# A change to a kernel

A Trainium2 kernel in raw Bass. Each change is traced through the code before it is run; then its result is given, and at the end why.

## The inputs

From the reference program:

~~~python
kernel_name = 'mk_prb_d2_jaxref_r8_d96c57'
~~~

The reference program's inputs, by name, type and shape:

~~~text
L0_attn_x: float32 [4, 1024, 128]
L0_attn_W_qkv: float32 [128, 384]
L0_attn_W_o: float32 [128, 128]
L0_ffn_wqkv: float32 [2, 128, 1536]
L0_ffn_q_scale: float32 [2, 64]
L0_ffn_k_scale: float32 [2, 64]
L0_ffn_wo: float32 [2, 512, 128]
L0_ffn_ln_g: float32 [2, 128]
L0_ffn_ln_b: float32 [2, 128]
L0_ffn_w1: float32 [2, 128, 682]
L0_ffn_b1: float32 [2, 682]
L0_ffn_w2: float32 [2, 341, 128]
L0_ffn_b2: float32 [2, 128]
L1_attn_Wq: float32 [128, 128]
L1_attn_Wk: float32 [128, 128]
L1_attn_Wv: float32 [128, 128]
L1_attn_Wo: float32 [128, 128]
L1_ffn_gate_w: float32 [8, 128]
L1_ffn_gate_b: float32 [8]
L1_ffn_w1: float32 [8, 128, 512]
L1_ffn_b1: float32 [8, 512]
L1_ffn_w2: float32 [8, 512, 128]
L1_ffn_b2: float32 [8, 128]
~~~

## The kernel

This version passes the check below. Parts that the changes do not touch are left out, as marked.

~~~python
import math
from contextlib import ExitStack
import numpy as np
import concourse.bass as bass
from concourse import mybir
F32 = mybir.dt.float32
BF16 = mybir.dt.bfloat16
U32 = mybir.dt.uint32
ALU = mybir.AluOpType
ACT = mybir.ActivationFunctionType
AX = mybir.AxisListType
B, T, D = 4, 1024, 128
NT = T // 128
# ... lines 14 to 16 left out
DEPTH, LH, LD = 2, 8, 64
INNER = LH * LD
WIN = 64
HID = int(D * 4 * 2 / 3)
# ... lines 21 to 26 left out
def constant_arrays():
    c = {}
    c["ident"] = np.eye(128, dtype=np.float32)
# ... lines 30 to 33 left out
    q = p % WIN
    allowed = (q <= j - 0) & (j <= q + WIN)
    window = np.where(allowed, 0.0, -BIG)
    first = np.where(allowed & ~((p < WIN) & (j < WIN)), 0.0, -BIG)
# ... lines 38 to 43 left out
    d = np.arange(D) % DH
    c["rope"] = np.stack([cos.T[d % half], sin.T[d % half] * np.where(d < half, -1.0, 1.0)[:, None]], axis=1).astype(np.float32)
    idx = np.arange(0, LD, 2, dtype=np.float32)
    inv = (np.float32(1.0) / np.float32(10000.0) ** (idx / np.float32(LD))).astype(np.float32)
# ... lines 48 to 50 left out
    base = ((idx + np.float32(0.4 * LD)) / np.float32(1.4 * LD)).astype(np.float32)
    power = ((t - T // 2) / np.float32(WIN // 2)).astype(np.float32)
    sc = base[None, :].astype(np.float64) ** power[:, None].astype(np.float64)
    sc = np.concatenate([sc, sc], -1)
    sign = np.where(np.arange(LD) < LD // 2, -1.0, 1.0)[None, :]
    tabs = np.stack([np.cos(fr) * sc * 8.0, np.sin(fr) * sc * sign * 8.0,
                     np.cos(fr) / sc, np.sin(fr) / sc * sign], axis=0)
    c["xpos"] = tabs.reshape(4, NT, 128, LD).transpose(2, 0, 1, 3).astype(np.float32).copy()
    return c
def build(nc, a, c, out):
    ctx = ExitStack()
    with ctx:
        taken = {}
        def sb(name, shape, dt=F32, where=ctx):
            taken[name] = taken.get(name, 0) + 1
            return where.enter_context(nc.sbuf_tensor(name if taken[name] == 1 else f"{name}_{taken[name]}", shape, dt))
        sems = {}
        def S(name):
            if name not in sems:
                sems[name] = ctx.enter_context(nc.semaphore(name))
            return sems[name]
        PS = ctx.enter_context(nc.psum_tensor("PS", [128, 8, 512], F32))
        parts_dram = nc.dram_tensor("parts_dram", (2, 128, 3, T), BF16, kind="Internal").ap()
        max_dram = nc.dram_tensor("max_dram", (HG, 3, GH * NT, 128), BF16, kind="Internal").ap()
        w_attn0 = sb("w_attn0", [128, 5, D])
        w_out0 = sb("w_out0", [128, D])
        w_attn1 = sb("w_attn1", [128, 5, D])
        w_out1 = sb("w_out1", [128, D])
        w_qkv = sb("w_qkv", [128, DEPTH, 3 * INNER])
        w_o = sb("w_o", [128, DEPTH, 4, D])
        w_up = sb("w_up", [128, DEPTH, 2 * HID])
        w_down = sb("w_down", [128, DEPTH, 3, D])
        b_up = sb("b_up", [128, DEPTH, 2, 3])
        b_down = sb("b_down", [128, DEPTH, D])
# ... lines 85 to 88 left out
        b_e2 = sb("b_e2", [NT * E, NT, D])
        ident = sb("ident", [128, 128])
# ... lines 91 to 96 left out
        xpos = sb("xpos", [128, DEPTH, 4, NT, LD])
        minus_half = sb("minus_half", [128, 2 * LH])
        tie = sb("tie", [128, E, E])
        x_tok = sb("x_tok", [128, NT, D])
        xs_tok = sb("xs_tok", [128, NT, D])
# ... lines 102 to 110 left out
        def end_phase():
            nc.all_engine_barrier()
            for s in sems.values():
                nc.gpsimd.sem_clear(s)
            nc.all_engine_barrier()
        with ExitStack() as tmp:
            windowf = sb("windowf", [128, 2, 128], F32, tmp)
            causalf = sb("causalf", [128, 2, 128], F32, tmp)
            xposf = sb("xposf", [128, 4, NT, LD], F32, tmp)
            scales = sb("scales", [128, DEPTH, 4, LD], F32, tmp)
            loads = [
                (w_attn0[:], a["w_attn0"]), (w_out0[:], a["w_out0"]), (w_attn1[:], a["w_attn1"]), (w_out1[:], a["w_out1"]),
                (w_qkv[:], a["w_qkv"]), (w_o[:], a["w_o"]), (w_up[:], a["w_up"]),
# ... lines 124 to 127 left out
                (ident[:], c["ident"]), (causalf[:], c["causal"]), (keep[:], c["keep"]), (windowf[:], c["window"]),
# ... lines 129 to 131 left out
            with nc.Block() as block:
# ... lines 133 to 146 left out
                def _(dve):
                    dve.wait_ge(S("weights_in"), 16 * len(loads))
                    dve.tensor_copy(identb[:], ident[:])
# ... lines 150 to 152 left out
                    for l in range(DEPTH):
                        for k in range(4):
                            dve.tensor_tensor(xpos[:, l, k], xposf[:, k], scales[:, l, k].unsqueeze(1).to_broadcast([128, NT, LD]), ALU.mult)
        end_phase()
        def layer_norm(block, x, dst, ready, tag, before_pow=None):
            @block.vector
            def _(dve):
# ... lines 160 to 167 left out
                dve.tensor_scalar(var_eps[:], mean_var[:, :, 1], 1e-5, None, ALU.add).then_inc(S(tag + "_var"), 1)
                dve.wait_ge(S(tag + "_rstd"), 1)
                for i in range(NT):
                    dve.tensor_scalar(dst[:, i, :], x[:, i, :], mean_var[:, i, 0:1], rstd[:, i:i + 1],
                                      ALU.subtract, ALU.mult).then_inc(S(tag + "_normed"), 1)
# ... lines 173 to 182 left out
        def shifted_evac(eng, copy, bank, half, sem):
            t0 = 512 * half
            copy(hT[0:64, t0:t0 + 512], PS[0:64, bank, :])
            n = 512 if half == 0 else 511
            return copy(hT[64:128, t0 + 1:t0 + 1 + n], PS[64:128, bank, 0:n])
        def act_copy(act):
            return lambda o, i: act.activation(o, i, ACT.Copy)
        def projections(block, w, xT, phi, Vst, r_q, r_k, scr, parts, Qs, Ks):
            @block.tensor
            def _(pe):
# ... lines 193 to 200 left out
                if phi:
                    pe.wait_ge(S("rotated"), 2)
                    pe.wait_ge(S("v_out"), 1)
                    for i in range(NT):
                        last = pe.transpose(PS[:, i // 4, 128 * (i % 4):128 * (i % 4) + 128], r_k[:, 128 * i:128 * i + 128], ident[:])
                    last.then_inc(S("k_turned"), 1)
            @block.vector
            def _(dve):
                link = chain(dve, S("proj_dve"))
                for n, r in enumerate((r_q, r_k)):
# ... lines 211 to 215 left out
                    if phi:
                        link(dve.tensor_tensor(r[:], scr[:, 0], scr[:, 1], ALU.add))
                        dve.tensor_scalar(scr[:, 0], r[:], 0.0, None, ALU.min).then_inc(S("phi_in"), 1)
                        dve.wait_ge(S("phi_out"), n + 1)
                        dve.scalar_tensor_tensor(r[:], r[:], 0.0, scr[:, 1], ALU.max, ALU.add).then_inc(S("rotated"), 1)
                    else:
                        dve.tensor_tensor(r[:], scr[:, 0], scr[:, 1], ALU.add).then_inc(S("rotated"), 1)
                    dve.wait_ge(S("rotated"), n + 1)
                    link(dve.tensor_copy(parts[:, n, 0], r[:]))
                    link(dve.tensor_tensor(scr[:, 0], r[:], parts[:, n, 0], ALU.subtract))
                    link(dve.tensor_copy(parts[:, n, 1], scr[:, 0]))
                    link(dve.tensor_tensor(scr[:, 1], scr[:, 0], parts[:, n, 1], ALU.subtract))
# ... lines 228 to 230 left out
            def _(act):
                if phi:
                    for n in range(2):
                        act.wait_ge(S("phi_in"), n + 1)
                        act.activation(scr[:, 1], scr[:, 0], ACT.Exp).then_inc(S("phi_out"), 1)
                act.wait_ge(S("proj_v"), 1)
                for j in range(2):
                    last = act.activation(Vst[:, 4 * j:4 * j + 4, :, 0:DH],
                                          PS[:, j, :].rearrange("p (i h d) -> p i h d", i=4, h=H), ACT.Copy)
# ... lines 240 to 260 left out
        def out_projection(pe_wait, block, y_tok, yT, w, dst, tag):
            @block.tensor
            def _(pe):
                pe_wait(pe)
                for i in range(NT):
                    last = pe.transpose(PS[:, i // 4, 128 * (i % 4):128 * (i % 4) + 128], y_tok[:, i, :], ident[:])
# ... lines 267 to 272 left out
            def _(act):
                act.wait_ge(S(tag + "_turned"), 1)
                for j in range(2):
                    act.activation(yT[:, 512 * j:512 * j + 512], PS[:, j, :], ACT.Copy).then_inc(S(tag + "_yT"), 1)
            @block.vector
            def _(dve):
                dve.wait_ge(S(tag + "_out"), 1)
                for j in range(2):
                    dve.tensor_tensor(dst[:, 4 * j:4 * j + 4, :], x_tok[:, 4 * j:4 * j + 4, :],
                                      PS[:, 2 + j, :].rearrange("p (i d) -> p i d", i=4), ALU.add)
        x_dram = a["x"].rearrange("b (i p) d -> b p i d", p=128)
        out_dram = out.rearrange("b (i p) d -> b p i d", p=128)
        with nc.Fori(0, B) as b:
            with nc.Block() as block:
# ... lines 287 to 289 left out
                layer_norm(block, x_tok, xs_tok, lambda dve: dve.wait_ge(S("x_in"), 16), "ln0")
                @block.tensor
                def _(pe):
                    for i in range(NT):
                        pe.wait_ge(S("ln0_normed"), i + 1)
                        last = pe.transpose(PS[:, i // 4, 128 * (i % 4):128 * (i % 4) + 128], xs_tok[:, i, :], ident[:])
# ... lines 296 to 298 left out
                def _(act):
                    for j in range(2):
                        act.wait_ge(S("xT_bank"), j + 1)
                        act.activation(xT[:, 512 * j:512 * j + 512], PS[:, j, :], ACT.Copy)
            end_phase()
            with ExitStack() as tmp:
                Vst = sb("Vst", [128, NT, H, SLOT], F32, tmp)
                y_tok = sb("y_tok", [128, NT, D], F32, tmp)
# ... lines 307 to 334 left out
                for m in range(N_UNITS + LEAD + 12):
# ... lines 336 to 343 left out
                    if GH <= n and n % GH == 0 and n // GH <= N_UNITS // GH:
                        order.append(("values", n // GH - 1))
# ... lines 346 to 349 left out
                with nc.Block() as block:
                    @block.tensor
                    def _(pe):
# ... lines 353 to 379 left out
                        def values(v):
                            g, k = divmod(v, len(blocks2))
                            i, lo, hi = blocks2[k]
                            pe.wait_ge(S("exp"), GH * (v + 1))
                            if k == 0 and g:
                                pe.wait_ge(S("O_copied"), g)
                            bank = lo // 512
                            for h in range(GH):
                                last = pe.matmul(PS[SLOT * h:SLOT * h + SLOT, 5 + bank, lo - 512 * bank:hi - 512 * bank],
                                                 Vst[:, i, GH * g + h, :], P[:, (GH * v + h) % NP, 0:hi - lo],
                                                 start=(i == 0), stop=(i == (3, NT - 1)[bank]))
                            last.then_inc(S("values"), 1)
                        def turn_max(g):
# ... lines 393 to 397 left out
                            pe.transpose(PS[0:GH * NT, 7, 0:128], mx[:, g % 2, :, :, 0], ident[:]).then_inc(S("m_turned"), 1)
                        def turn_out(g, j):
# ... lines 400 to 403 left out
                            for k in range(4):
                                i = 4 * j + k
                                last = pe.transpose(PS[:, 7, 128 * k:128 * k + 128], O[:, 128 * i:128 * i + 128], ident[:])
                            last.then_inc(S("O_turned"), 1)
                        for step, k in order:
                            if step == "max":
                                max_scores(k)
                            elif step == "key":
                                key_scores(k)
                            elif step == "values":
                                values(k)
                            elif step == "turn_max":
# ... lines 416 to 419 left out
                    def _(dve):
# ... lines 421 to 431 left out
                        def split(g):
# ... lines 433 to 438 left out
                            link(dve.tensor_tensor(mT2[:], mT[:], m_parts[:, 0], ALU.subtract))
                            link(dve.tensor_copy(m_parts[:, 1], mT2[:]))
                            link(dve.tensor_tensor(mT[:], mT2[:], m_parts[:, 1], ALU.subtract))
                            dve.tensor_copy(m_parts[:, 2], mT[:]).then_inc(S("m_parts"), 1)
                            dve.wait_ge(S("m_parts"), g + 1)
                        def normalise(g, j):
# ... lines 445 to 447 left out
                            dve.tensor_tensor(y_tok[:, 4 * j:4 * j + 4, 32 * g:32 * g + 32].rearrange("p i (h d) -> p i h d", h=GH),
                                              o[:, :, :, 0:DH], den[:].unsqueeze(3).to_broadcast([128, 4, GH, DH]), ALU.mult).then_inc(S("y"), 1)
                            dve.wait_ge(S("y"), 2 * g + j + 1)
                        for step, k in order:
# ... lines 452 to 455 left out
                            elif step == "turn_max":
                                split(k)
                            elif step == "turn_out":
                                normalise(*k)
                    @block.scalar
                    def _(act):
                        def copy_out(act, g):
                            act.wait_ge(S("values"), (g + 1) * len(blocks2))
                            if g:
                                act.wait_ge(S("O_turned"), 2 * g)
                            act.activation(O[:], PS[:, 5:7, :].rearrange("p a b -> p (a b)"), ACT.Copy).then_inc(S("O_copied"), 1)
                        for n in range(N_UNITS):
                            g, u = divmod(n, U)
                            i, lo, hi = blocks2[u // GH]
                            if u == 2 and g:
                                copy_out(act, g - 1)
                            act.wait_ge(S("key_scores"), n + 1)
                            if n >= NP:
                                act.wait_ge(S("values"), (n - NP) // GH + 1)
                            act.activation(P[:, n % NP, 0:hi - lo], PS[:, 3 + n % 2, 0:hi - lo], ACT.Exp,
                                           scale=1.0 / math.sqrt(DH)).then_inc(S("exp"), 1)
                        copy_out(act, HG - 1)
                    @block.gpsimd
                    def _(pool):
                        pool.memset(zero_rows[:], 0.0).then_inc(S("zero_rows"), 1)
                    @block.sync
                    def _(sp):
                        def stack(g):
                            if g >= 3:
                                sp.wait_ge(S("key_scores"), (g - 2) * U)
                            sp.dma_start(Qs[M_ROW:M_ROW + 3, g % 3], zero_rows[:]).then_inc(S(f"q_in{g}"), 16)
                            for k in range(6):
                                restack(sp, Qs[:, g % 3], 0, k, GH * g, GH, 0, T, S(f"q_in{g}"))
                                restack(sp, Ks[:, g % 3], 1, k, GH * g, GH, 0, T, S(f"k_in{g}"))
                        sp.wait_ge(S("zero_rows"), 1)
                        for g in range(3):
                            stack(g)
                        for g in range(HG):
                            sp.wait_ge(S("m_parts"), g + 1)
                            sp.dma_start(max_dram[g].rearrange("j r t -> r j t"), m_parts[:]).then_inc(S("m_out"), 16)
                            sp.wait_ge(S("m_out"), 16 * (g + 1))
                            sp.dma_start(Qs[M_ROW:M_ROW + 3, g % 3], max_dram[g].rearrange("j (h i) t -> j h (i t)", h=GH)).then_inc(S("m_in"), 16)
                            if g == 1:
                                stack(3)
                end_phase()
                with nc.Block() as block:
                    out_projection(lambda pe: None, block, y_tok, yT, w_out0, x_tok, "o0")
                end_phase()
            for l in range(DEPTH):
                with ExitStack() as tmp:
                    NV = 4
                    raw = sb("raw", [128, 2, 3, INNER], F32, tmp)
                    sq = sb("sq", [128, 2, INNER], F32, tmp)
                    ra = sb("ra", [128, 2, INNER], F32, tmp)
                    rb = sb("rb", [128, 2, INNER], F32, tmp)
                    ss = sb("ss", [128, 2, LH], F32, tmp)
                    nrm = sb("nrm", [128, 2, LH], F32, tmp)
                    qk = sb("qk", [128, 2, INNER], F32, tmp)
                    qT = sb("qT", [128, 2, 4, 128], F32, tmp)
# ... lines 515 to 529 stand in the diff
                        def _(pe):
                            for i in range(NT):
                                pe.transpose(PS[:, i // 4, 128 * (i % 4):128 * (i % 4) + 128], xs_tok[:, i, :], ident[:]).then_inc(S("h_turned"), 1)
                            def project(i):
                                if i == 0:
                                    pe.wait_ge(S("set"), 1)
                                    pe.wait_ge(S("hT"), 2)
                                else:
                                    pe.wait_ge(S("raw"), i)
                                for n in range(3):
                                    if n == 2 and i >= 4:
# ... lines 541 to 579 stand in the diff
                                        for g in range(2):
                                            last = pe.matmul(PS[64 * w:64 * w + 64, 5 + g, 128 * k:128 * k + 128],
                                                             qT[LD * g:LD * g + LD, i % 2, k, 64 * w:64 * w + 64],
                                                             kT[LD * g:LD * g + LD, k, 128 * i + 64 * w:128 * i + 64 * w + 128],
# ... lines 584 to 622 stand in the diff
                                act.wait_ge(S("h_turned"), 4 * (j + 1))
                                shifted_evac(act, act_copy(act), j, j, None).then_inc(S("hT"), 1)
                            def raw_qkv(i):
                                act.wait_ge(S("qkv"), i + 1)
                                if i >= 2:
                                    act.wait_ge(S("rot"), 2 * (i - 1))
# ... lines 629 to 661 stand in the diff
                            dve.memset(kT[:, :, 0:WIN], 0.0)
                            dve.memset(V_B[0:64, 0, :, 0:LD], 0.0)
                            dve.memset(hT[64:128, 0:1], 0.0)
                            for V in (V_A, V_B):
                                last = dve.memset(V[:, :, :, LD:LD + 1], 1.0)
                            last.then_inc(S("set"), 1)
                            def rotate(i):
                                dve.wait_ge(S("sq"), i + 1)
                                dve.reduce_sum(ss[:], sq[:].rearrange("p n (h d) -> p n h d", h=LH), AX.X).then_inc(S("ss"), 1)
                                if i:
                                    dve.wait_ge(S("qk"), i)
                                for n in range(2):
                                    x = raw[:, i % 2, n].rearrange("p (h a d) -> p h a d", h=LH, a=2)
                                    cos = xpos[:, l, 2 * n, i].unsqueeze(1).to_broadcast([128, LH, LD])
                                    sin = xpos[:, l, 2 * n + 1, i].rearrange("p (a d) -> p a d", a=2).unsqueeze(1).to_broadcast([128, LH, 2, LD // 2])
                                    dve.tensor_tensor(ra[:, n].rearrange("p (h d) -> p h d", h=LH), raw[:, i % 2, n].rearrange("p (h d) -> p h d", h=LH), cos, ALU.mult)
                                    dve.tensor_tensor(rb[:, n].rearrange("p (h a d) -> p h a d", h=LH, a=2), x[:, :, ::-1, :], sin, ALU.mult).then_inc(S("rot"), 1)
                                dve.wait_ge(S("rot"), 2 * (i + 1))
# ... lines 680 to 703 stand in the diff
                                last.then_inc(S("o"), 1)
# ... lines 705 to 719 stand in the diff
                                pool.wait_ge(S("ss"), i + 1)
                                if i:
                                    pool.wait_ge(S("qk"), i)
                                pool.tensor_scalar(nrm[:], ss[:], 1e-24, None, ALU.max).then_inc(S("norm2"), 1)
                                pool.wait_ge(S("norm2"), i + 1)
                                pool.tensor_tensor(nrm[:].rearrange("p n h -> p (n h)"), nrm[:].rearrange("p n h -> p (n h)"), minus_half[:, 0:2 * LH], ALU.pow).then_inc(S("nrm"), 1)
                        @block.sync
                        def _(sp):
                            sp.wait_ge(S("set"), 1)
                            for i in range(NT):
                                sp.wait_ge(S("raw"), i + 1)
                                v = raw[:, i % 2, 2].rearrange("p (h d) -> p h d", h=LH)
                                if i >= NV:
                                    sp.wait_ge(S("pv"), 2 * (i - NV + 1))
                                sp.dma_start(V_A[:, i % NV, :, 0:LD], v).then_inc(S(f"v_in{i % NV}"), 16)
                                sp.dma_start(V_B[64:128, i % NV, :, 0:LD], v[0:64]).then_inc(S(f"v_in{i % NV}"), 16)
                                if i + 1 < NT:
                                    if i + 1 >= NV:
                                        sp.wait_ge(S("pv"), 2 * (i + 2 - NV))
                                    sp.dma_start(V_B[0:64, (i + 1) % NV, :, 0:LD], v[64:128]).then_inc(S(f"v_low{(i + 1) % NV}"), 16)
                    end_phase()
                with ExitStack() as tmp:
                    hs = sb("hs", [128, NT, D], F32, tmp)
                    hn = sb("hn", [128, T], F32, tmp)
                    gl = sb("gl", [128, 2, 512], F32, tmp)
                    hid = sb("hid", [128, 3, T], F32, tmp)
                    with nc.Block() as block:
                        @block.sync
                        def _(sp):
                            sp.dma_start(hs[1:128, :, 64:], xs_tok[0:127, :, 64:]).then_inc(S("shift"), 16)
                            sp.dma_start(hs[0:1, 1:, 64:], xs_tok[127:128, 0:NT - 1, 64:]).then_inc(S("shift"), 16)
                        def first_token(pool):
                            pool.memset(hs[0:1, 0, 64:], 0.0).then_inc(S("first"), 1)
                        def ready(dve):
                            link = chain(dve, S("hs_dve"))
                            link(dve.tensor_copy(hs[:, :, 0:64], xs_tok[:, :, 0:64]))
                            dve.wait_ge(S("first"), 1)
                            dve.wait_ge(S("shift"), 32)
                        layer_norm(block, hs, hs, ready, "lnf", first_token)
                        @block.tensor
                        def _(pe):
                            for i in range(NT):
                                pe.wait_ge(S("lnf_normed"), i + 1)
                                last = pe.transpose(PS[:, i // 4, 128 * (i % 4):128 * (i % 4) + 128], hs[:, i, :], ident[:])
                                if i % 4 == 3:
                                    last.then_inc(S("hn_turned"), 1)
                            def up(n):
# ... lines 767 to 794 left out
                        def _(dve):
                            for j in range(2):
                                dve.wait_ge(S("hn_turned"), j + 1)
                                dve.tensor_scalar(hn[:, 512 * j:512 * j + 512], PS[:, j, :], ln_gb[:, l, 0:1], ln_gb[:, l, 1:2], ALU.mult, ALU.add).then_inc(S("hn"), 1)
                            dve.tensor_tensor(xs_tok[:], xs_tok[:], b_down[:, l].unsqueeze(1).to_broadcast([128, NT, D]), ALU.add).then_inc(S("xb"), 1)
                            for n in range(6):
                                j, cw = n // 3, HID_CHUNKS[n % 3][1]
                                dve.wait_ge(S("gelu"), n + 1)
                                dve.scalar_tensor_tensor(hid[0:cw, n % 3, 512 * j:512 * j + 512], PS[0:cw, 2 + 2 * (n % 2), :], b_up[0:cw, l, 0, n % 3:n % 3 + 1],
                                                         gl[0:cw, n % 2, :], ALU.add, ALU.mult).then_inc(S("hid"), 1)
                            dve.wait_ge(S("xb"), 1)
                            for j in range(2):
                                dve.wait_ge(S("down"), j + 1)
                                dve.tensor_tensor(xs_tok[:, 4 * j:4 * j + 4, :], xs_tok[:, 4 * j:4 * j + 4, :], PS[:, 6 + j, :].rearrange("p (i d) -> p i d", i=4), ALU.add)
                    end_phase()
            with nc.Block() as block:
                def both(dve):
                    link = chain(dve, S("both"))
                    link(dve.tensor_tensor(x_tok[:], x_tok[:], xs_tok[:], ALU.add))
                layer_norm(block, x_tok, xs_tok, both, "ln1")
                @block.tensor
                def _(pe):
                    for i in range(NT):
                        pe.wait_ge(S("ln1_normed"), i + 1)
                        last = pe.transpose(PS[:, i // 4, 128 * (i % 4):128 * (i % 4) + 128], xs_tok[:, i, :], ident[:])
# ... lines 820 to 822 left out
                def _(act):
                    for j in range(2):
                        act.wait_ge(S("xT_bank"), j + 1)
                        act.activation(xT[:, 512 * j:512 * j + 512], PS[:, j, :], ACT.Copy)
            end_phase()
            with ExitStack() as second:
                w_e1 = sb("w_e1", [128, E, EH], F32, second)
                w_e2 = sb("w_e2", [128, E, 4, D], F32, second)
                with ExitStack() as tmp:
# ... lines 832 to 834 left out
                    y_tok = sb("y_tok1", [128, NT, D], F32, tmp)
# ... lines 836 to 844 left out
                    k_tok = sb("k_tok", [128, NT, D], F32, tmp)
# ... lines 846 to 850 left out
                    with nc.Block() as block:
                        @block.tensor
                        def _(pe):
# ... lines 854 to 884 left out
                            def turn_out(i):
# ... lines 886 to 888 left out
                                for g in range(HG):
                                    last = pe.transpose(PS[:, 7, 128 * g:128 * g + 128], O[:, g, :], ident[:])
# ... lines 891 to 903 left out
                        def _(dve):
# ... lines 905 to 908 left out
                            def normalise(i):
# ... lines 910 to 913 left out
                                dve.tensor_tensor(y_tok[:, i, :].rearrange("p (g h d) -> p g h d", g=HG, h=GH), o[:, :, :, 0:DH],
                                                  den[:].unsqueeze(3).to_broadcast([128, HG, GH, DH]), ALU.mult).then_inc(S("y"), 1)
                            for i in range(NT):
                                for g in range(HG):
# ... lines 918 to 921 left out
                                    dve.tensor_tensor(A[:, n % 4], PS[:, 2 + n % 2, :].rearrange("p (k t) -> p k t", k=GH),
                                                      keep[:].unsqueeze(1).to_broadcast([128, GH, 128]), ALU.mult).then_inc(S("kept"), 1)
                                if i + 1 < NT:
# ... lines 925 to 927 left out
                                    dve.tensor_tensor(KV[:, (i + 1) % 2], PS[:, 6, :].rearrange("p (h s) -> p h s", h=H),
                                                      head_of[:].unsqueeze(2).to_broadcast([128, H, SLOT]), ALU.mult).then_inc(S("state"), 1)
# ... lines 930 to 933 left out
                        def _(act):
                            for i in range(NT):
# ... lines 936 to 938 left out
                                act.activation(O[:].rearrange("p g t -> p (g t)"), PS[:, 4 + i % 2, :], ACT.Copy).then_inc(S("O_copied"), 1)
# ... lines 940 to 954 left out
                with ExitStack() as tmp:
# ... lines 956 to 963 left out
                    with nc.Block() as block:
                        jobs = [(e, j) for e in range(E) for j in range(2)]
                        @block.tensor
                        def _(pe):
# ... lines 968 to 986 left out
                            for n in range(len(jobs)):
                                if n + 1 < len(jobs):
                                    up(n + 1)
                                if n == 0:
                                    pe.wait_ge(S("gw"), 1)
                                    pe.transpose(PS[0:NT * E, 7, 0:128], gw[:].rearrange("p i e -> p (i e)"), ident[:]).then_inc(S("gw_turned"), 1)
# ... lines 993 to 998 left out
                        def _(act):
                            act.wait_ge(S("gate_less"), 1)
                            act.activation(gate[:], gate[:], ACT.Exp).then_inc(S("gate_exp"), 1)
# ... lines 1002 to 1008 left out
                        def _(dve):
# ... lines 1010 to 1012 left out
                            link(dve.tensor_tensor(gate[:], PS[:, 7, 0:NT * E].rearrange("p (i e) -> p i e", i=NT), b_gate[:].unsqueeze(1).to_broadcast([128, NT, E]), ALU.add))
                            mine, other = gate[:].unsqueeze(3).to_broadcast(shape), gate[:].unsqueeze(2).to_broadcast(shape)
                            dve.tensor_tensor(gt[:], other, mine, ALU.is_gt)
                            link(dve.tensor_tensor(eq[:], other, mine, ALU.is_equal))
                            link(dve.tensor_tensor(eq[:].rearrange("p i e f -> p i (e f)"), eq[:].rearrange("p i e f -> p i (e f)"),
                                                   tie[:].rearrange("p e f -> p (e f)").unsqueeze(1).to_broadcast([128, NT, E * E]), ALU.mult))
                            link(dve.tensor_tensor(gt[:], gt[:], eq[:], ALU.add))
                            dve.reduce_sum(rank[:], gt[:], AX.X)
                            link(dve.reduce_max(top[:], gate[:], AX.X))
                            dve.tensor_tensor(gate[:], gate[:], top[:].unsqueeze(2).to_broadcast([128, NT, E]), ALU.subtract).then_inc(S("gate_less"), 1)
# ... lines 1023 to 1027 left out
                            dve.tensor_tensor(gw[:], gw[:], top[:].unsqueeze(2).to_broadcast([128, NT, E]), ALU.mult).then_inc(S("gw"), 1)
# ... lines 1029 to 1031 left out
                            for j in range(2):
                                link(dve.tensor_tensor(x_tok[:, 4 * j:4 * j + 4, :], x_tok[:, 4 * j:4 * j + 4, :], PS[:, 5 + j, :].rearrange("p (i d) -> p i d", i=4), ALU.add))
                            for n, (e, j) in enumerate(jobs):
# ... lines 1035 to 1037 left out
                                for k in range(4):
                                    i = 4 * j + k
                                    last = dve.scalar_tensor_tensor(x_tok[:, i, :], PS[:, 3 + n % 2, 128 * k:128 * k + 128], gw[:, i, e:e + 1], x_tok[:, i, :], ALU.mult, ALU.add)
# ... lines 1041 to 1047 left out
def lay_out(**i):
    import numpy as np
    n = {k: np.asarray(v) for k, v in i.items()}
    rot = (np.arange(D) // DH) * DH + (np.arange(D) % DH + DH // 2) % DH
    a = {"x": n["L0_attn_x"]}
    w = n["L0_attn_W_qkv"]
    q, k, v = w[:, :D], w[:, D:2 * D], w[:, 2 * D:]
# ... lines 1055 to 1060 left out
    a["w_o"] = n["L0_ffn_wo"].reshape(DEPTH, 4, 128, D).transpose(2, 0, 1, 3)
    a["w_up"] = n["L0_ffn_w1"].transpose(1, 0, 2)
    pad = np.zeros((DEPTH, 384, D), n["L0_ffn_w2"].dtype)
    pad[:, :HID] = n["L0_ffn_w2"]
    a["w_down"] = pad.reshape(DEPTH, 3, 128, D).transpose(2, 0, 1, 3)
# ... lines 1066 to 1071 left out
    swap = (np.arange(LD) + LD // 2) % LD
# ... lines 1073 to 1077 left out
    a["w_e2"] = n["L1_ffn_w2"].reshape(E, 4, 128, D).transpose(2, 0, 1, 3)
    blk = np.zeros((NT, E, NT, D), n["L1_ffn_b2"].dtype)
    for t in range(NT):
        blk[t, :, t] = n["L1_ffn_b2"]
    a["b_e2"] = blk.reshape(NT * E, NT, D)
    return {k: np.ascontiguousarray(v) for k, v in a.items()}
def kernel(**inputs):
# ... lines 1085 to 1098 left out
    out = nc.dram_tensor("out_0", (B, T, D), _mybir.dt.float32, kind="ExternalOutput").ap()
# ... lines 1100 to 1102 left out
~~~

## The check

Each version is built for the chip and then run in the instruction-level simulator with its race detector on. The run must end, and the outputs must be finite and agree with the reference within bounds. A version can fail by a data race, a semaphore race, a deadlock, NaN or inf, wrong values, a read of memory that it has not written, or a refusal by the build. The simulator fills memory that was never written with NaN and refuses most reads of bytes that still belong to an earlier tile. The race detector takes semaphore waits and drains, with what follows from them, as order. Queue order serves between TensorE's matmuls and transposes, except in the row-tile case below; on another engine it does not order a compute instruction's write after an earlier compute instruction's read, whatever the distance. It also counts as data races, when nothing orders them, two engines on one PSUM bank and 32-partition quadrant, reads included; two matmuls from different row tiles of one tiling mode into one bank and quadrant; and two Pool instructions in which different Q7 cores both read or both write the same 16 partitions, the cores being counted from each operand's start partition. A wait on an engine's compute instruction covers its earlier compute instructions. Most reads of SBUF or PSUM bytes last written under another tensor's name are refused, padding included.

## Change 1, to the kernel above

~~~diff
--- before.py
+++ after.py
@@ -515,15 +515,14 @@
                     kT = sb("kT", [128, 4, WIN + T], F32, tmp)
                     V_A = sb("V_A", [128, NV, LH, LD + 1], F32, tmp)
                     V_B = sb("V_B", [128, NV, LH, LD + 1], F32, tmp)
-                    sm = sb("sm", [128, LH, 128], F32, tmp)
+                    sm = sb("sm", [128, 2, LH, 128], F32, tmp)
                     PT = sb("PT", [128, LH, 128], F32, tmp)
                     mxl = sb("mxl", [128, LH], F32, tmp)
                     rd = sb("rd", [128, LH], F32, tmp)
                     o_tok = sb("o_tok", [128, INNER], F32, tmp)
                     oT = sb("oT", [128, 4, 128], F32, tmp)
                     with nc.Block() as block:
-                        def bank_uses(n, s):
-                            return min(s + 1, NT) + max(s - 1, 0) + (max(s - 2, 0) if n == 0 else 0)
+                        OUT_BANK = {0: 7, 1: 2}
                         def low_uses(i):
                             return (i - 1) // NV + 1 if i % NV else i // NV
                         @block.tensor
@@ -541,39 +540,40 @@
                                         pe.wait_ge(S("o"), i - 3)
                                     last = pe.matmul(PS[:, n, :], hT[:, 128 * i:128 * i + 128], w_qkv[:, l, INNER * n:INNER * n + INNER], start=True, stop=True)
                                 last.then_inc(S("qkv"), 1)
-                            def turn_qk(i):
-                                pe.wait_ge(S("qk"), i + 1)
-                                for n in range(2):
-                                    if i:
-                                        pe.wait_ge(S(f"bank{3 + n}"), bank_uses(n, i - 1))
-                                    for k in range(4):
-                                        last = pe.transpose(PS[:, 3 + n, 128 * k:128 * k + 128], qk[:, n, 128 * k:128 * k + 128], ident[:])
-                                    last.then_inc(S(f"turned_qk{n}"), 1)
                             def turn_o(i):
                                 pe.wait_ge(S("o"), i + 1)
-                                pe.wait_ge(S("bank3"), bank_uses(0, i + 2) + (i + 3 < NT))
                                 for k in range(4):
                                     last = pe.transpose(PS[:, 3, 128 * k:128 * k + 128], o_tok[:, 128 * k:128 * k + 128], ident[:])
                                 last.then_inc(S("o_turned"), 1)
-                            def turn_p(i):
-                                pe.wait_ge(S("p"), i + 1)
-                                for g in (1, 0):
-                                    s = i + 1
-                                    pe.wait_ge(S(f"bank{3 + g}"), bank_uses(g, s) + (s + 1 < NT) + (g == 0 and i >= 1))
-                                    for k in range(4):
-                                        last = pe.transpose(PS[:, 3 + g, 128 * k:128 * k + 128], sm[:, 4 * g + k, :], ident[:])
-                                    last.then_inc(S(f"turned_p{g}"), 1)
+                            def turn_p(g, i):
+                                if g == 1:
+                                    pe.wait_ge(S("p"), i + 1)
+                                elif i >= 1:
+                                    pe.wait_ge(S("o_features"), i)
+                                for k in range(4):
+                                    last = pe.transpose(PS[:, 3 + g, 128 * k:128 * k + 128], sm[:, i % 2, 4 * g + k, :], ident[:])
+                                last.then_inc(S(f"turned_p{g}"), 1)
+                            def turn_qk(n, i):
+                                if n == 1:
+                                    pe.wait_ge(S("qk"), i + 1)
+                                if i >= 2:
+                                    pe.wait_ge(S(f"p_features{n}"), i - 1)
+                                for k in range(4):
+                                    last = pe.transpose(PS[:, 3 + n, 128 * k:128 * k + 128], qk[:, n, 128 * k:128 * k + 128], ident[:])
+                                last.then_inc(S(f"turned_qk{n}"), 1)
                             def back(i):
-                                pe.wait_ge(S("bank3"), bank_uses(0, i + 2) + (i + 3 < NT) + 1)
+                                pe.wait_ge(S("o_features"), i + 1)
+                                if i:
+                                    pe.wait_ge(S("xs"), i)
                                 for k in range(4):
-                                    last = pe.matmul(PS[:, 7, 0:D], oT[:, k, :], w_o[:, l, k, :], start=(k == 0), stop=(k == 3))
+                                    last = pe.matmul(PS[:, 7, 512 - D:512], oT[:, k, :], w_o[:, l, k, :], start=(k == 0), stop=(k == 3))
                                 last.then_inc(S("back"), 1)
                             def scores(i):
                                 for n in range(2):
-                                    pe.wait_ge(S(f"bank{3 + n}"), bank_uses(n, i - 1) + 1 if i else 1)
+                                    pe.wait_ge(S(f"qk_features{n}"), i + 1)
+                                if i:
+                                    pe.wait_ge(S("less_max"), i)
                                 for g in range(2):
-                                    if i:
-                                        pe.wait_ge(S("p"), i)
                                     pe.matmul(PS[:, 5 + g, :], identb[:], windowb[:, min(i, 1)].rearrange("p r j -> p (r j)"), start=True, stop=False, skip_group_check=True)
                                 for k in range(4):
                                     for w in range(2):
@@ -584,39 +584,45 @@
                                                              start=False, stop=(k == 3), skip_group_check=True)
                                             if k == 3 and w == 1:
                                                 last.then_inc(S("scores"), 1)
-                            def values(i):
-                                pe.wait_ge(S(f"v_in{i % NV}"), 32 * (i // NV + 1))
-                                if i:
-                                    pe.wait_ge(S(f"v_low{i % NV}"), 16 * low_uses(i))
-                                for g, bank in ((1, 2), (0, 7)):
-                                    pe.wait_ge(S(f"bank{3 + g}"), bank_uses(g, i + 2))
-                                    if g == 1:
-                                        pe.wait_ge(S("raw"), min(i + 4, NT))
-                                    elif i:
-                                        pe.wait_ge(S("xs"), i)
-                                    for k in range(4):
-                                        for w, V in ((0, V_B), (1, V_A)):
-                                            last = pe.matmul(PS[64 * w:64 * w + 64, bank, 128 * k:128 * k + LD + 1],
-                                                             PT[:, 4 * g + k, 64 * w:64 * w + 64], V[:, i % NV, 2 * k + g, :], start=True, stop=True)
-                                    last.then_inc(S("pv"), 1)
+                            def values(g, i):
+                                if g == 1:
+                                    pe.wait_ge(S(f"v_in{i % NV}"), 32 * (i // NV + 1))
+                                    if i:
+                                        pe.wait_ge(S(f"v_low{i % NV}"), 16 * low_uses(i))
+                                    pe.wait_ge(S("raw"), min(i + 4, NT))
+                                elif i:
+                                    pe.wait_ge(S("o"), i)
+                                pe.wait_ge(S(f"p_features{g}"), i + 1)
+                                for k in range(4):
+                                    for w, V in ((0, V_B), (1, V_A)):
+                                        last = pe.matmul(PS[64 * w:64 * w + 64, OUT_BANK[g], (LD + 1) * k:(LD + 1) * (k + 1)],
+                                                         PT[:, 4 * g + k, 64 * w:64 * w + 64], V[:, i % NV, 2 * k + g, :], start=True, stop=True)
+                                last.then_inc(S("pv"), 1)
                             project(0)
                             project(1)
-                            turn_qk(0)
+                            turn_qk(1, 0)
+                            turn_qk(0, 0)
                             for s in range(NT + 2):
-                                if s + 2 < NT:
-                                    project(s + 2)
-                                if s + 1 < NT:
-                                    turn_qk(s + 1)
-                                if s >= 2:
-                                    turn_o(s - 2)
-                                if 1 <= s <= NT:
-                                    turn_p(s - 1)
-                                if s >= 2:
-                                    back(s - 2)
                                 if s < NT:
                                     scores(s)
                                 if 1 <= s <= NT:
-                                    values(s - 1)
+                                    turn_p(1, s - 1)
+                                if s >= 2:
+                                    turn_o(s - 2)
+                                if s + 2 < NT:
+                                    project(s + 2)
+                                if 1 <= s <= NT:
+                                    turn_p(0, s - 1)
+                                if s + 1 < NT:
+                                    turn_qk(1, s + 1)
+                                if s >= 2:
+                                    back(s - 2)
+                                if 1 <= s <= NT:
+                                    values(1, s - 1)
+                                if s + 1 < NT:
+                                    turn_qk(0, s + 1)
+                                if 1 <= s <= NT:
+                                    values(0, s - 1)
                         @block.scalar
                         def _(act):
                             for j in range(2):
@@ -629,33 +635,43 @@
                                     act.wait_ge(S(f"v_in{(i - 2) % NV}"), 32 * ((i - 2) // NV + 1))
                                     act.wait_ge(S(f"v_low{(i - 1) % NV}"), 16 * low_uses(i - 1))
                                 act.activation(raw[:, i % 2].rearrange("p n d -> p (n d)"), PS[:, 0:3, :].rearrange("p n d -> p (n d)"), ACT.Copy).then_inc(S("raw"), 1)
+                            def squares(i):
                                 act.wait_ge(S("raw"), i + 1)
                                 if i:
                                     act.wait_ge(S("ss"), i)
                                 act.activation(sq[:], raw[:, i % 2, 0:2], ACT.Square).then_inc(S("sq"), 1)
-                            def features(i):
+                            def weights_out(g, i):
+                                act.wait_ge(S(f"turned_p{g}"), i + 1)
+                                act.activation(PT[:, 4 * g:4 * g + 4].rearrange("p k t -> p (k t)"), PS[:, 3 + g, :], ACT.Copy).then_inc(S(f"p_features{g}"), 1)
+                            def q_out(i):
                                 act.wait_ge(S("turned_qk0"), i + 1)
-                                act.activation(qT[:, i % 2].rearrange("p k t -> p (k t)"), PS[:, 3, :], ACT.Copy).then_inc(S("bank3"), 1)
+                                act.activation(qT[:, i % 2].rearrange("p k t -> p (k t)"), PS[:, 3, :], ACT.Copy).then_inc(S("qk_features0"), 1)
+                            def k_out(i):
                                 act.wait_ge(S("turned_qk1"), i + 1)
-                                act.activation(kT[:, :, WIN + 128 * i:WIN + 128 * i + 128], PS[:, 4, :].rearrange("p (k t) -> p k t", k=4), ACT.Copy).then_inc(S("bank4"), 1)
-                            raw_qkv(0)
-                            raw_qkv(1)
-                            features(0)
+                                act.activation(kT[:, :, WIN + 128 * i:WIN + 128 * i + 128], PS[:, 4, :].rearrange("p (k t) -> p k t", k=4), ACT.Copy).then_inc(S("qk_features1"), 1)
+                            for i in range(2):
+                                raw_qkv(i)
+                                squares(i)
+                            k_out(0)
+                            q_out(0)
                             for s in range(NT + 2):
+                                if 1 <= s <= NT:
+                                    weights_out(1, s - 1)
+                                if s >= 2:
+                                    act.wait_ge(S("o_turned"), s - 1)
+                                    act.activation(oT[:].rearrange("p k t -> p (k t)"), PS[:, 3, :], ACT.Copy).then_inc(S("o_features"), 1)
+                                if s < NT:
+                                    act.wait_ge(S("less_max"), s + 1)
+                                    act.activation(sm[:, s % 2], sm[:, s % 2], ACT.Exp).then_inc(S("p"), 1)
                                 if s + 2 < NT:
                                     raw_qkv(s + 2)
+                                if 1 <= s <= NT:
+                                    weights_out(0, s - 1)
+                                if s + 2 < NT:
+                                    squares(s + 2)
                                 if s + 1 < NT:
-                                    features(s + 1)
-                                if s >= 2:
-                                    act.wait_ge(S("o_turned"), s - 1)
-                                    act.activation(oT[:].rearrange("p k t -> p (k t)"), PS[:, 3, :], ACT.Copy).then_inc(S("bank3"), 1)
-                                if 1 <= s <= NT:
-                                    for g in (1, 0):
-                                        act.wait_ge(S(f"turned_p{g}"), s)
-                                        act.activation(PT[:, 4 * g:4 * g + 4].rearrange("p k t -> p (k t)"), PS[:, 3 + g, :], ACT.Copy).then_inc(S(f"bank{3 + g}"), 1)
-                                if s < NT:
-                                    act.wait_ge(S("less_max"), s + 1)
-                                    act.activation(sm[:], sm[:], ACT.Exp).then_inc(S("p"), 1)
+                                    k_out(s + 1)
+                                    q_out(s + 1)
                         @block.vector
                         def _(dve):
                             link = chain(dve, S("local_dve"))
@@ -680,24 +696,24 @@
                                 link(dve.tensor_tensor(ra[:], ra[:], rb[:], ALU.add))
                                 dve.wait_ge(S("nrm"), i + 1)
                                 if i:
-                                    dve.wait_ge(S("turned_qk1"), i)
+                                    dve.wait_ge(S("turned_qk0"), i)
                                 dve.tensor_tensor(qk[:].rearrange("p n (h d) -> p (n h) d", h=LH), ra[:].rearrange("p n (h d) -> p (n h) d", h=LH),
                                                   nrm[:].rearrange("p n h -> p (n h)").unsqueeze(2).to_broadcast([128, 2 * LH, LD]), ALU.mult).then_inc(S("qk"), 1)
                             def less_max(i):
-                                if i:
-                                    dve.wait_ge(S("turned_p0"), i)
+                                if i >= 2:
+                                    dve.wait_ge(S("turned_p0"), i - 1)
                                 for g in range(2):
                                     dve.wait_ge(S("scores"), 2 * i + 2)
                                     s = PS[:, 5 + g, :].rearrange("p (k j) -> p k j", k=4)
                                     link(dve.reduce_max(mxl[:, 4 * g:4 * g + 4], s, AX.X))
-                                    last = dve.tensor_tensor(sm[:, 4 * g:4 * g + 4, :], s, mxl[:, 4 * g:4 * g + 4].unsqueeze(2).to_broadcast([128, 4, 128]), ALU.subtract)
+                                    last = dve.tensor_tensor(sm[:, i % 2, 4 * g:4 * g + 4, :], s, mxl[:, 4 * g:4 * g + 4].unsqueeze(2).to_broadcast([128, 4, 128]), ALU.subtract)
                                 last.then_inc(S("less_max"), 1)
                             def over_sum(i):
                                 if i:
                                     dve.wait_ge(S("o_turned"), i)
-                                for g, bank in ((1, 2), (0, 7)):
+                                for g in (1, 0):
                                     dve.wait_ge(S("pv"), 2 * i + 2 - g)
-                                    o = PS[:, bank, :].rearrange("p (k s) -> p k s", k=4)
+                                    o = PS[:, OUT_BANK[g], 0:4 * (LD + 1)].rearrange("p (k s) -> p k s", k=4)
                                     link(dve.reciprocal(rd[:, 4 * g:4 * g + 4], o[:, :, LD]))
                                     last = dve.tensor_tensor(o_tok[:].rearrange("p (k g d) -> p k g d", k=4, g=2)[:, :, g, :], o[:, :, 0:LD],
                                                              rd[:, 4 * g:4 * g + 4].unsqueeze(2).to_broadcast([128, 4, LD]), ALU.mult)
@@ -705,15 +721,15 @@
                             rotate(0)
                             rotate(1)
                             for s in range(NT + 2):
+                                if s < NT:
+                                    less_max(s)
+                                if s + 2 < NT:
+                                    rotate(s + 2)
+                                if 1 <= s <= NT:
+                                    over_sum(s - 1)
                                 if s >= 2:
                                     dve.wait_ge(S("back"), s - 1)
-                                    dve.tensor_tensor(xs_tok[:, s - 2, :], xs_tok[:, s - 2, :], PS[:, 7, 0:D], ALU.add).then_inc(S("xs"), 1)
-                                if s < NT:
-                                    less_max(s)
-                                if 1 <= s <= NT:
-                                    over_sum(s - 1)
-                                if s + 2 < NT:
-                                    rotate(s + 2)
+                                    dve.tensor_tensor(xs_tok[:, s - 2, :], xs_tok[:, s - 2, :], PS[:, 7, 512 - D:512], ALU.add).then_inc(S("xs"), 1)
                         @block.gpsimd
                         def _(pool):
                             for i in range(NT):
~~~

### Trace

**Step 1, the hunks.**
- Allocation: `sm` gains a slot dimension, [128, 2, LH, 128]. `bank_uses` goes and `OUT_BANK = {0: 7, 1: 2}` comes.
- PE functions: `bank3`/`bank4` give way to `qk_features0/1`, `p_features0/1`, `o_features`. `turn_p`, `turn_qk` and `values` are split by half. `back` moves to bank 7 columns 384:512, `values` to columns 65k:65k+65 of banks 2 and 7.
- PE order per s: scores(s), turn_p(1,s-1), turn_o(s-2), project(s+2), turn_p(0,s-1), turn_qk(1,s+1), back(s-2), values(1,s-1), turn_qk(0,s+1), values(0,s-1).
- ACT: `squares`, `weights_out`, `q_out`, `k_out` are separated and reordered.
- DVE: `rotate` waits `turned_qk0`, `less_max` waits `turned_p0` one trip later, `over_sum` uses packed columns, the `xs` add moves last.

**Step 2, bank 3, which lost all its counted waits.** PE writers in order: qk0(0); s=0: qk0(1); s=1: p0(0), qk0(2); s=2: o(0), p0(1), qk0(3). Each needs the ACT read of the one before.
- qk0(1) follows scores(0), which waits `qk_features0` >= 1, so q_out(0) is done.
- p0(0) follows scores(1), waiting 2. qk0(2) waits `p_features0` >= 1.
- o(0) follows scores(2), waiting 3; p0(1) waits `o_features` >= 1; qk0(3) waits `p_features0` >= 2.
- s=7: o(5) follows scores(7), waiting 8; the last writer before was qk0(7).
- s=8 has no scores. Is o(6) unguarded against the read of p0(6)? values(0,6) at s=7 waited `p_features0` >= 7 on the same PE queue. At s=9, o(7) follows values(0,7), which waited 8. Every trip is held.

**Step 3, bank 4.** qk1(1) follows scores(0) with `qk_features1` >= 1. p1(0) follows scores(1) with 2. qk1(2) waits `p_features1` >= 1. At s=8, p1(7) follows values(1,6), which waited `p_features1` >= 7. Ordered.

**Step 4, bank 2.** `project(s+2)` writes it, ACT reads it as raw, values(1,s-1) overwrites it, DVE reads that. values(1,i) waits `raw` >= min(i+4, NT): at s=1, i=0, that is 4, so raw(3) is done; at s=7 it is 8. The DVE read of over_sum(s-2) precedes turn_o(s-2), which waits `o` >= s-1 and stands before both project and values. `o` is incremented after the g loop, by its indentation. At s=1 project(3) meets no earlier values. No conflict.

**Step 5, bank 7.** Columns 0:260 and 384:512 are disjoint, but the bank rule still applies. values(0,i) no longer waits `xs`, only `o` >= i. Can it write while the `xs` add reads? On DVE at trip s, over_sum(s-1) waits `pv` >= 2(s-1)+2, the completion of values(0,s-1), and xs(s-2) comes after it. So that add begins only after values(0,s-1). The next PE write is back(s-1), which waits `xs` >= s-1 and follows turn_o(s-1) with `o` >= s, covering over_sum(s-1). For s=9, back(7) waits `xs` >= 7. No overlap in time.

Does values' `start=True` spoil the pending `back` result? The Trainium skill's PSUM page says such a matmul clears written bits over the bank and not data. The four `back` matmuls run consecutively, so their own sum is closed before the clear. The result survives to be read.

**Step 6, PSUM contents.** Four blocks of 65 fill 0:260 over both 64-partition halves. `o` reads exactly 0:4*65, s=65, with index LD as the sum column. All words read are written, and fp32 offsets are 4-byte multiples.

**Step 7, `sm` slots.** less_max(i) for i >= 2 waits `turned_p0` >= i-1, that is turn_p(0,i-2); turn_p(1,i-2) is earlier on PE. The exp of i-2 is behind these through `p`. i=0 and i=1 use fresh slots. ACT and PE index i%2 alike. `mxl`: less_max(i) waits for scores(i), which waited `less_max` >= i, so the old reads have ended.

**Step 8, other buffers.**
- `qk`: rotate(i) waits `turned_qk0` >= i; half 0 is now the later transpose, so both halves are read.
- `qT`: q_out(i) waits turned_qk0 i+1, issued after scores(i-1), so slot i-2 is free. `kT` columns are disjoint.
- `PT`: weights_out(g,i) follows turn_p(g,i), later than values(g,i-1).
- `oT`: the copy for i follows turn_o(i), later than back(i-1).
- `rd`, `o_tok`: over_sum(i) waits `o_turned` >= i, whose turn_o(i-1) waited `o` >= i, covering the old DVE reads.
- `raw`: raw_qkv(i) waits `rot` >= 2(i-1), which implies squares(i-2), itself behind `sq`. `sq`: squares(i) waits `ss` >= i.

**Step 9, deadlock.** Prologue: ACT does raw(0), sq(0), raw(1), sq(1); sq(1) needs `ss` 1 from rotate(0); rotate(1) needs qk0(0) on PE, which needs `qk` 1. It advances.

Trip 2: scores(2), less_max(2); turn_p(1,1) and turn_o(0) feed ACT's first two copies; exp(2) follows less_max(2), raw(4) follows project(4); turn_p(0,1) needs `o_features` 1, already given. sq(4) then frees rotate(4) with qk0(3), which needs back(0), values(1,1) with `raw` 5, and `p_features0` 2. over_sum(1) needs values(0,1), with `o` 1 from trip 1. xs(0) needs back(0). SP at tile s needs at most `pv` 2(s-2), from PE trip s-2.

Trips 8 and 9: turn_o(6), turn_p(0,7), back(6), values, then turn_o(7), back(7) with `xs` 7 from DVE trip 8. No cycle.

**Step 10, space and semaphores.** `sm` grows 4 KiB per partition; the phase's printed temporaries come to about 83 KiB, and the full total cannot be formed from the printed lines. Three net new semaphores, each with one incrementing engine, are cleared by `end_phase`.

**Step 11, weighing.** No fault was met. The riskiest access is the late `xs` read of bank 7 beside values(0,s-1); `dve.wait_ge(S("pv"), 2 * i + 2 - g)` before it and `pe.wait_ge(S("xs"), i)` in `back` close it. The forecast is a pass.

Verdict before the run: it passes the check (chance of passing: 88 in 100).

### Result

The version passed the check.

## Why change 1 passed

A near version failed with a data race:

~~~text
PsumBankConflict: PSUM bank conflict (core 0): DVE READ(PS) and the earlier PE WRITE(PS) both use PSUM bank 7, partitions 0-31, and nothing orders them: the earlier instruction is PE instruction #1072 and engine DVE is only synchronized with PE instructions through #1065.
Prior Instruction I-3285 :  PE Matmult out=[dt.float32@PS_set+3779:[[4096, 64], [1, 65]]] in=[dt.float32@V_B_set+910:[[2080, 128], [1, 65]], dt.float32@PT_set+384:[[1024, 128], [1, 64]]] start_tensor_calc=True stop_tensor_calc=True tile_size=(128, 64) tile_position=(0, 0) 
[cut]
~~~

From that version to this one:

~~~diff
--- before.py
+++ after.py
@@ -726,9 +726,9 @@
                                 if s + 2 < NT:
                                     rotate(s + 2)
+                                if 1 <= s <= NT:
+                                    over_sum(s - 1)
                                 if s >= 2:
                                     dve.wait_ge(S("back"), s - 1)
                                     dve.tensor_tensor(xs_tok[:, s - 2, :], xs_tok[:, s - 2, :], PS[:, 7, 512 - D:512], ALU.add).then_inc(S("xs"), 1)
-                                if 1 <= s <= NT:
-                                    over_sum(s - 1)
                         @block.gpsimd
                         def _(pool):
~~~

It could most easily have broken in PSUM bank 7. `back(s-2)` leaves its sum in columns 384:512, then `values(0, s-1)` writes columns 0:260, and DVE reads both. The columns are disjoint, but the check and the Trainium skill's PSUM page forbid two engines on one bank and quadrant whatever the columns.

Before the change, `pe.wait_ge(S("xs"), i)` stood before values' bank-7 writes. Now they wait `o` and `p_features0`, neither of which covers that add, so DVE's order must protect the read. `over_sum(s - 1)` stands before the `xs_tok` add, and its g=0 `dve.wait_ge(S("pv"), 2 * i + 2 - g)` waits for all of `values(0, s-1)`. `back`'s own `pe.wait_ge(S("xs"), i)` holds the next bank-7 write.

In the near version the add came before `over_sum(s - 1)`, with no wait before it that covers `values(0, s-1)`: the latest, `turned_qk0` in `rotate(s + 2)` where that runs, ends at `turn_qk(0, s+1)`. The message's matmul writes `PS_set+3779`, bank 7 column 195, from `PT_set+384`: `values(0, i)`, k=3, w=0. `V_B_set+910` is slot 1, so i is 1 or 5. It is the seventh of that call's eight matmuls, so #1065 is the instruction just before the call. The message cuts off the DVE instruction; likely it is the add. The pass shows the order in the simulator; a chip was not run.

The trace in hindsight. The forecast was right. Step 5 decided it: the add comes after `over_sum(s-1)`, whose `pv` wait covers `values(0,s-1)`, and the near version's message concerns that very pairing.

Step 5's "only `o` >= i" is incomplete: values(0,i) also waits `p_features0` >= i+1, which does not order the `xs` add, so its conclusion stands.

Step 10 is false in "about 83 KiB": the printed temporaries total 83,392 bytes, about 81.4 KiB, before padding. It rightly left the full total open, since other allocations are left out; the build's acceptance settles space. The result also settles, for the simulator, the recounted waits of banks 2, 3 and 4 in steps 2 to 4 and the absence of a cycle in step 9.

To carry over. When a change drops a semaphore wait before a TensorE write to a PSUM bank that VectorE also reads at other columns, find the remaining wait that orders every such read against the write. Check the order of the reader's own steps too, since moving one read ahead of the step that waits opens a bank conflict if nothing else orders that read and the write.
